# A change to a kernel

A Trainium2 kernel in raw Bass. Each change is traced through the code before it is run; then its result is given, and at the end why.

## The inputs

The reference program's inputs, by name, type and shape:

~~~text
L0_attn_X: float32 [2, 1024, 512]
L0_attn_W_in: float32 [1536, 512]
L0_attn_b_in: float32 [1536]
L0_attn_W_out: float32 [512, 512]
L0_attn_b_out: float32 [512]
L0_ffn_gate_w: float32 [512, 1536]
L0_ffn_up_w: float32 [512, 1536]
L0_ffn_down_w: float32 [1536, 512]
L0_ffn_gate_scale: float32 [1536]
L0_ffn_up_scale: float32 [1536]
L0_ffn_down_scale: float32 [512]
~~~

## The kernel

This version passes the check below. Parts that the changes do not touch are left out, as marked.

~~~python
from contextlib import ExitStack
import numpy as np
import concourse.bass as bass
from concourse import mybir
P = 128
B, S, D, I = 2, 1024, 512, 1536
KC = D // P
IB = I // P
CH = 512
NCH = B * S // CH
TPC = CH // P
NT = B * S // P
# ... lines 13 to 15 left out
IPP = KC
NPI = IB // IPP
F32 = mybir.dt.float32
F16 = mybir.dt.float16
BF16 = mybir.dt.bfloat16
U32 = mybir.dt.uint32
ALU = mybir.AluOpType
# ... lines 23 to 40 stand in the diff
          + [("down", 0, t) for t in range(TPC)] + [("out", 0, t) for t in range(TPC)]
          + [("up", 1, i) for i in range(IB)]
          + [("down", 1, t) for t in range(TPC)] + [("out", 1, t) for t in range(TPC)])
PLACE_A = {key: n for n, key in enumerate(RING_A)}
PLACE_B = {key: n for n, key in enumerate(RING_B)}
# ... lines 46 to 52 left out
def build(nc, x, w_in_t, b_qc, b_k, b_v, w_out_t, b_out, gate_w, up_w, down_w, gate_s, up_s, down_s,
          cos_f, sin_f, cos_t, sin_t, out):
    with ExitStack() as ctx:
        def sb(name, shape, dt=F32):
            return ctx.enter_context(nc.sbuf_tensor(name, shape, dt))
        def psum(name, shape, dt=F32):
            return ctx.enter_context(nc.psum_tensor(name, shape, dt))
        def sem(name):
            return ctx.enter_context(nc.semaphore(name))
        wg = sb("wg", [P, KC, I], F16)
        wu = sb("wu", [P, KC, I], F16)
        wd = sb("wd", [P, IB, D], BF16)
        wi_hi = sb("wi_hi", [P, KC, 3 * D], F16)
        wi_lo = sb("wi_lo", [P, KC, 3 * D], F16)
        wo_hi = sb("wo_hi", [P, KC, D], F16)
        wo_lo = sb("wo_lo", [P, KC, D], F16)
# ... lines 69 to 81 stand in the diff
        sint = sb("sint", [P, TPB, HALF])
        bk_row = sb("bk_row", [P, D])
# ... lines 84 to 123 stand in the diff
        asc = sb("asc", [P, 2, KC])
# ... lines 125 to 131 stand in the diff
        table_t_landed = sem("table_t_landed")
# ... lines 133 to 139 left out
        rstd_ready = sem("rstd_ready")
        xn_ready = sem("xn_ready")
        xn_hi_ready = sem("xn_hi_ready")
        xn_lo_ready = sem("xn_lo_ready")
# ... lines 144 to 149 left out
        rounded = sem("rounded")
# ... lines 151 to 158 stand in the diff
        ksq_ready = sem("ksq_ready")
# ... lines 160 to 172 left out
        down_ready = sem("down_ready")
# ... lines 174 to 187 stand in the diff
            eng.wait_ge(raw_landed[PIECE[key] % NRAW], 16 * (PIECE[key] // NRAW + 1))
        def raw_source(key):
            kind, n = key
            if kind in "qkv":
# ... lines 192 to 197 left out
            src = gate_w if kind == "g" else up_w
            return src[:, n * D:(n + 1) * D].rearrange("(k p) i -> p k i", p=P)
        def split_of(key):
            kind = key[0]
            if kind == "o":
                return wo_hi[:, :, :], wo_lo[:, :, :], 3
            c = "qkv".index(kind) * D
            return wi_hi[:, :, c:c + D], wi_lo[:, :, c:c + D], "kvq".index(kind)
        def wait_converted(eng, key):
            if key in QUANT:
                eng.wait_ge(rounded, quant_at(key, KC - 1) + 1)
            else:
                eng.wait_ge(w_lo_ready, KC * (split_of(key)[2] + 1))
        block = ctx.enter_context(nc.Block())
# ... lines 212 to 220 stand in the diff
                sp.dma_start(raw[:, n % NRAW, :, :], raw_source(PIECES[n])).then_inc(raw_landed[n % NRAW], 16)
            def load_xf(t):
                if t >= 2:
                    sp.wait_ge(out_ready, t - 1)
                sp.dma_start(xf[:, t % 2, :], x[t * P:(t + 1) * P, :]).then_inc(xf_landed[t % 2], 16)
# ... lines 226 to 236 stand in the diff
                load_x(t)
# ... lines 238 to 252 left out
        def _(pool):
            own = [0]
            def done(ins):
                own[0] += 1
                ins.then_inc(pool_done, 1)
                return own[0]
            pool.memset(ident[:, :], 0.0).then_inc(ident_zero, 1)
            pool.memset(ones[:, :], 1.0).then_inc(consts_ready, 1)
            pool.memset(mhalf[:, :], -0.5).then_inc(consts_ready, 1)
# ... lines 262 to 265 left out
            def rsqrt_var(t):
# ... lines 267 to 292 stand in the diff
            def add_kv(t):
                pool.wait_ge(kv_ready, t + 1)
                if t % TPB == 0:
                    if t:
                        pool.wait_ge(a_full, at_a("asum", 0, 0) + 1)
                    pool.tensor_copy(kv_sum[:, :], kk[:, t % 2, :]).then_inc(kv_added, 1)
                else:
                    pool.wait_ge(kv_added, t)
                    pool.tensor_tensor(kv_sum[:, :], kv_sum[:, :], kk[:, t % 2, :], ALU.add).then_inc(kv_added, 1)
# ... lines 302 to 309 stand in the diff
                c0 = (j % 2) * CH
                c, s = cosf[:, c0:c0 + CH], sinf[:, c0:c0 + CH]
                pool.wait_ge(q_ready, KC * j + 2)
                done(pool.tensor_tensor(qtmp[:, 0, :], q32[:, 0, :], c, ALU.mult))
                done(pool.tensor_tensor(qtmp[:, 1, :], q32[:, 1, :], s, ALU.mult))
                n = done(pool.tensor_tensor(qtmp[:, 2, :], q32[:, 0, :], s, ALU.mult))
                pool.wait_ge(pool_done, n)
                pool.tensor_tensor(q32[:, 0, :], qtmp[:, 0, :], qtmp[:, 1, :], ALU.subtract).then_inc(q_rotated, 1)
                pool.wait_ge(q_rotated, 2 * j + 1)
                n = done(pool.tensor_tensor(qtmp[:, 0, :], q32[:, 1, :], c, ALU.mult))
                pool.wait_ge(pool_done, n)
                pool.tensor_tensor(q32[:, 1, :], qtmp[:, 0, :], qtmp[:, 2, :], ALU.add).then_inc(q_rotated, 1)
# ... lines 322 to 370 stand in the diff
            act.dma_start(gs[:, :], gate_s).then_inc(small_landed, 16)
            act.dma_start(us[:, :], up_s).then_inc(small_landed, 16)
            act.dma_start(bq[:, :], b_qc).then_inc(small_landed, 16)
            for row, src in rows:
# ... lines 375 to 380 left out
            def xn_high(t):
                act.wait_ge(xn_ready, t + 1)
                if t >= 2:
                    act.wait_ge(turned, t - 1)
                nc.scalar.activation(xn_hl[:, t % 2, 0, :], xn[:, t % 2, :], ACT.Copy).then_inc(xn_hi_ready, 1)
            def evacuate_turned(t):
                act.wait_ge(turned, t + 1)
                c = (t % TPC) * P
# ... lines 389 to 399 stand in the diff
                    n = quant_at(key, k)
                    if n >= 3:
                        act.wait_ge(rounded, n - 2)
                    nc.scalar.activation(magic[:, n % 3, :], raw_of(key)[:, k, :], ACT.Copy, scale=MAGIC_UP)\
                        .then_inc(scaled_up, 1)
# ... lines 405 to 410 stand in the diff
            def scale_down(n):
                act.wait_ge(rounded, KC * (QUANT.index(("d", n)) + 1))
# ... lines 413 to 419 stand in the diff
                    .then_inc(ksq_ready, 1)
            def silu_gate(j, i):
                n = IB * j + i
                act.wait_ge(a_full, at_a("gate", j, i) + 1)
                if n >= 2:
                    act.wait_ge(fuse_ready, n - 1)
                nc.scalar.activation(silu_g[:, n % 2, :], ring_a[at_a("gate", j, i) % NA][:, :], ACT.Silu,
                                     scale=ngs[:, i:i + 1]).then_inc(silu_ready, 1)
            def fuse_high(j, i):
                n = IB * j + i
                act.wait_ge(fuse_ready, n + 1)
                nc.scalar.activation(fu_hi[:, i, :], fuse[:, n % 2, :], ACT.Copy).then_inc(fu_hi_ready, 1)
# ... lines 432 to 446 stand in the diff
                    nc.scalar.activation(q32[:, m, :], ring_a[a % NA][:, :], ACT.Identity, bias=bq[:, m:m + 1],
                                         scale=inv[:, SC["q"]:SC["q"] + 1]).then_inc(q_ready, 1)
            def y_high(j):
                act.wait_ge(asc_ready, j // 2 + 1)
                for m in (2, 3, 0, 1):
# ... lines 452 to 455 left out
                    nc.scalar.activation(y_hi[:, m, :], q32[:, m, :], ACT.Copy, scale=asc[:, j // 2, m:m + 1])\
                        .then_inc(y_hi_ready, 1)
            def silu_down(j):
                for t in range(j * TPC, (j + 1) * TPC):
# ... lines 460 to 495 stand in the diff
            def done(ins):
                own[0] += 1
                ins.then_inc(dve_done, 1)
                return own[0]
# ... lines 500 to 542 stand in the diff
                dve.wait_ge(scale_ready, ORD[key[0]] + 1)
                for k in range(KC):
# ... lines 545 to 564 stand in the diff
                    return wd[:, n * KC + k, :]
                return (wg if kind == "g" else wu)[:, k, n * D:(n + 1) * D]
            def quantise(key, k0, k1):
# ... lines 568 to 590 left out
            def take_k(t):
# ... lines 592 to 596 left out
                dve.scalar_tensor_tensor(kk[:, t % 2, :], ring_b[n % NB][:, :], inv[:, SC["k"]:SC["k"] + 1],
                                         bk_row[:, :], ALU.mult, ALU.add).then_inc(k_ready, 1)
            def take_v(t):
# ... lines 600 to 604 left out
                dve.scalar_tensor_tensor(vv[:, :], ring_b[n % NB][:, :], inv[:, SC["v"]:SC["v"] + 1],
# ... lines 606 to 611 stand in the diff
            def fuse_block(j, i):
                n = IB * j + i
# ... lines 614 to 618 left out
                if j == 0 and i % IPP == 0:
                    dve.wait_ge(scale_ready, ORD[f"f{i // IPP}"] + 1)
                dve.scalar_tensor_tensor(fuse[:, n % 2, :], ring_b[b % NB][:, :], nus[:, i:i + 1],
                                         silu_g[:, n % 2, :], ALU.mult, ALU.mult).then_inc(fuse_ready, 1)
            def fuse_low(j, i):
                n = IB * j + i
                dve.wait_ge(fu_hi_ready, n + 1)
                dve.tensor_tensor(fu_lo[:, i, :], fuse[:, n % 2, :], fu_hi[:, i, :], ALU.subtract)\
# ... lines 627 to 650 stand in the diff
                    b = at_b("down", j, t)
                    dve.wait_ge(b_full, b + 1)
                    if j:
                        dve.wait_ge(out_ready, j * TPC - TPC + t + 1)
# ... lines 655 to 671 stand in the diff
                    dve.scalar_tensor_tensor(y_lo[:, m, :], q32[:, m, :], asc[:, j // 2, m:m + 1], y_hi[:, m, :],
                                             ALU.mult, ALU.subtract).then_inc(y_lo_ready, 1)
            def take_out(j):
                y = SC[f"y{j // 2}"]
                for t in range(j * TPC, (j + 1) * TPC):
# ... lines 677 to 679 left out
                    if t >= 3:
# ... lines 681 to 705 stand in the diff
                        take_k(t)
                        if t % TPC:
                            times_v(t - 1)
                        take_v(t)
# ... lines 710 to 716 stand in the diff
                        take_k(t)
# ... lines 718 to 743 stand in the diff
            def fill_a(kind, j, n):
                a = at_a(kind, j, n)
# ... lines 746 to 748 left out
            def wait_a_free(a):
                b, n = divmod(a, len(RING_A))
                kind, jj, i = RING_A[n]
# ... lines 752 to 758 left out
            def wait_b_free(b):
                batch, n = divmod(b, len(RING_B))
                kind, jj, i = RING_B[n]
# ... lines 762 to 788 left out
            def kv_tile(t):
                j, c = t // TPC, (t % TPC) * P
                pe.wait_ge(xt_ready, t + 1)
                for n, w in enumerate("kv"):
                    dst = fill_b(w, j, t % TPC)
# ... lines 794 to 801 left out
            def gate_up(j):
                pe.wait_ge(xt_ready, TPC * (j + 1))
                for i in range(IB):
                    for kind, w, fill, full in (("g", wg, lambda: fill_a("gate", j, i), a_full),
                                                ("u", wu, lambda: fill_b("up", j, i), b_full)):
                        dst = fill()
                        if j == 0 and i % IPP == 0:
                            pe.wait_ge(rounded, quant_at((kind, i // IPP), KC - 1) + 1)
                        terms = []
                        for k in range(KC):
# ... lines 812 to 819 stand in the diff
                if j == 0:
                    pe.wait_ge(wd_ready, NPI)
                for t in range(TPC):
                    dst = fill_b("down", j, t)
# ... lines 824 to 828 left out
            def sum_tokens(b):
                dst = fill_a("asum", 2 * b, 0)
                pe.wait_ge(kv_added, TPB * (b + 1))
                pe.wait_ge(consts_ready, 2)
                for m in range(KC):
                    last = pe.matmul(dst[:, m:m + 1], kv_sum[:, m * P:(m + 1) * P], ones[:, :], start=True, stop=True)
                last.then_inc(a_full, 1)
            def queries(j):
                if j == 0:
                    wait_converted(pe, ("q", 0))
                for m in range(KC):
                    dst = fill_a("q", j, m)
                    terms = []
                    for k in range(KC):
                        hi, lo = wi_hi[:, k, m * P:(m + 1) * P], wi_lo[:, k, m * P:(m + 1) * P]
                        terms += [(hi, xt_hi[:, j % 2, k, :]), (hi, xt_lo[:, j % 2, k, :]), (lo, xt_hi[:, j % 2, k, :])]
                    products(dst[:, :], terms).then_inc(a_full, 1)
            def output(j):
# ... lines 847 to 850 left out
                for t in range(TPC):
                    dst = fill_b("out", j, t)
# ... lines 853 to 860 left out
            for j in range(NCH):
# ... lines 862 to 864 left out
                gate_up(j)
# ... lines 866 to 875 stand in the diff
    angle = (np.arange(S, dtype=np.float32)[:, None] * inv_freq[None, :]).astype(np.float64)
# ... lines 877 to 911 left out
~~~

## The check

Each version is built for the chip and then run in the instruction-level simulator with its race detector on. The run must end, and the outputs must be finite and agree with the reference within bounds. A version can fail by a data race, a semaphore race, a deadlock, NaN or inf, wrong values, a read of memory that it has not written, or a refusal by the build. The simulator fills memory that was never written with NaN and refuses most reads of bytes that still belong to an earlier tile.

## Change 1, to the kernel above

~~~diff
--- before.py
+++ after.py
@@ -23,18 +23,20 @@
 ACT = mybir.ActivationFunctionType
 AX_X = mybir.AxisListType.X
 RMAX = bass.bass_isa.ReduceOp.max
+RADD = bass.bass_isa.ReduceOp.add
 LN_EPS = 1e-5
 EXPONENT = 0x7F800000
 HALF_BIT = 0x00400000
 MAGIC_UP = float(2 ** 20)
 MAGIC_MIN = 1.5 * 2.0 ** 14
 TINY = 2.0 ** -60
+F16_MAX = 65504.0
 PIECES = ([("k", 0), ("v", 0)] + [(w, n) for n in range(NPI) for w in "gu"]
-          + [("d", n) for n in range(NPI)] + [("q", 0), ("o", 0)])
+          + [("q", 0)] + [("d", n) for n in range(NPI)] + [("o", 0)])
 PIECE = {key: n for n, key in enumerate(PIECES)}
 QUANT = [key for key in PIECES if key[0] in "gud"]
 NRAW = 2
-RING_A = ([("gate", 0, i) for i in range(IB)] + [("asum", 0, 0)] + [("q", 0, m) for m in range(KC)]
+RING_A = ([("gate", 0, i) for i in range(IB)] + [("q", 0, m) for m in range(KC)] + [("asum", 0, 0)]
           + [("gate", 1, i) for i in range(IB)] + [("q", 1, m) for m in range(KC)])
 RING_B = ([(w, 0, t) for t in range(TPC) for w in "kv"] + [("up", 0, i) for i in range(IB)]
           + [(w, 1, t) for t in range(TPC) for w in "kv"]
@@ -69,13 +71,14 @@
         raw = sb("raw", [P, NRAW, KC, D])
         xt_hi = sb("xt_hi", [P, 2, KC, CH], F16)
         xt_lo = sb("xt_lo", [P, 2, KC, CH], F16)
-        x_in = sb("x_in", [P, 3, D])
+        x_in = sb("x_in", [P, 4, D])
         xn = sb("xn", [P, 2, D])
         xn_hl = sb("xn_hl", [P, 2, 2, D], F16)
         bn6 = sb("bn6", [P, 2, 6])
         mv = sb("mv", [P, NT, 2])
         veps = sb("veps", [P, NT])
         rstd = sb("rstd", [P, NT])
+        shift = sb("shift", [P, NT])
         cosf = sb("cosf", [P, S])
         sinf = sb("sinf", [P, S])
         cost = sb("cost", [P, TPB, HALF])
@@ -84,40 +87,46 @@
         bv_row = sb("bv_row", [P, D])
         bo_row = sb("bo_row", [P, D])
         ds_row = sb("ds_row", [P, D])
-        kk = sb("kk", [P, 2, D])
+        kv_or_y = sb("kv_or_y", [P, 4, D])
+        kk = kv_or_y[:, 0:2, :]
+        vv = kv_or_y[:, 2, :]
+        square = kv_or_y[:, 3, :]
+        y_halves = kv_or_y[:, :, :].rearrange("p a e -> p (a e)").bitcast(F16)
+        y_hi = y_halves[:, 0:KC * CH].rearrange("p (m t) -> p m t", m=KC)
+        y_lo = y_halves[:, KC * CH:2 * KC * CH].rearrange("p (m t) -> p m t", m=KC)
         kcos = sb("kcos", [P, 2, HALF])
         ksin = sb("ksin", [P, 2, HALF])
-        vv = sb("vv", [P, D])
         ksq = sb("ksq", [P, NT])
         krn = sb("krn", [P, NT])
         kv_sum = sb("kv_sum", [P, D])
-        big = sb("big", [P, 2 * IB * CH], F16)
-        fu_hi = big[:, 0:IB * CH].rearrange("p (i t) -> p i t", i=IB)
-        fu_lo = big[:, IB * CH:2 * IB * CH].rearrange("p (i t) -> p i t", i=IB)
-        q32 = big[:, 0:2 * KC * CH].bitcast(F32).rearrange("p (m t) -> p m t", m=KC)
-        qtmp = big[:, 8 * CH:14 * CH].bitcast(F32).rearrange("p (m t) -> p m t", m=3)
-        y_hi = big[:, 14 * CH:18 * CH].rearrange("p (m t) -> p m t", m=KC)
-        y_lo = big[:, 18 * CH:22 * CH].rearrange("p (m t) -> p m t", m=KC)
+        fu_hi = sb("fu_hi", [P, IB, CH], F16)
+        fu_lo = sb("fu_lo", [P, IB, CH], F16)
+        q32 = raw[:, 0, :, :]
+        qtmp = raw[:, 1, 0:3, :]
         silu_g = sb("silu_g", [P, 2, CH])
         fuse = sb("fuse", [P, 2, CH])
         gg = sb("gg", [P, TPC, D])
         yy = sb("yy", [P, 3, D])
         magic = yy
-        square = sb("square", [P, D])
         xf = sb("xf", [P, 2, D])
         xb = sb("xb", [P, 2, D])
         msum = xb
         ident = sb("ident", [P, P], F16)
         ones = sb("ones", [P, 1])
-        mhalf = sb("mhalf", [P, 1])
+        mhalf = sb("mhalf", [P, 2])
         gs = sb("gs", [P, IB])
         ngs = sb("ngs", [P, IB])
         us = sb("us", [P, IB])
         nus = sb("nus", [P, IB])
         bq = sb("bq", [P, KC])
-        mx = sb("mx", [P, 24])
-        mr = sb("mr", [P, 24])
-        pw = sb("pw", [P, 24])
+        ssq = sb("ssq", [P, 13, KC])
+        ssqp = sb("ssqp", [P, 13])
+        norm2 = sb("norm2", [P, 13])
+        rnorm = sb("rnorm", [P, 13])
+        mx = sb("mx", [P, 8])
+        mr = sb("mr", [P, 8])
+        room = sb("room", [P, 2])
+        qmax = sb("qmax", [P, 2])
         inv = sb("inv", [P, 16])
         scl = sb("scl", [P, 16])
         asum = sb("asum", [P, 2, KC])
@@ -125,7 +134,7 @@
         ring_a = [psum(f"ring_a{n}", [P, 512]) for n in range(NA)]
         ring_b = [psum(f"ring_b{n}", [P, 512]) for n in range(NB)]
         turn = [psum(f"turn{n}", [P, 2, KC, P], F16) for n in range(2)]
-        x_landed = [sem(f"x_landed{n}") for n in range(3)]
+        x_landed = [sem(f"x_landed{n}") for n in range(4)]
         xf_landed = [sem(f"xf_landed{n}") for n in range(2)]
         raw_landed = [sem(f"raw_landed{n}") for n in range(NRAW)]
         small_landed = sem("small_landed")
@@ -151,8 +160,12 @@
         w_hi_ready = sem("w_hi_ready")
         w_lo_ready = sem("w_lo_ready")
         wd_ready = sem("wd_ready")
+        squares_ready = sem("squares_ready")
+        ssqp_ready = sem("ssqp_ready")
+        rnorm_ready = sem("rnorm_ready")
         part_max = sem("part_max")
         all_max = sem("all_max")
+        x_shifted = sem("x_shifted")
         scale_ready = sem("scale_ready")
         k_rotated = sem("k_rotated")
         k_ready = sem("k_ready")
@@ -174,14 +187,18 @@
         g_ready = sem("g_ready")
         xb_ready = sem("xb_ready")
         y_ready = sem("y_ready")
+        yg_ready = sem("yg_ready")
         out_ready = sem("out_ready")
         dve_done = sem("dve_done")
         pool_done = sem("pool_done")
-        MAXIMA = [("k", 0, 1), ("v", 1, 1), ("f0", 2, 4), ("f1", 6, 4), ("f2", 10, 4), ("q", 14, 2), ("o", 16, 1),
-                  ("a0", 17, 1), ("a1", 18, 1)]
+        NORMS = [("k", [("k", 0)]), ("v", [("v", 0)])] + [(f"f{n}", [("g", n), ("u", n)]) for n in range(NPI)] \
+            + [("q", [("q", 0)]), ("o", [("o", 0)])]
+        ORD = {name: n for n, (name, _) in enumerate(NORMS)}
+        MAXIMA = [("scales", 0, 3), ("a0", 3, 1), ("a1", 4, 1)]
         COL = {name: first for name, first, _ in MAXIMA}
-        ORD = {name: n for n, (name, _, _) in enumerate(MAXIMA)}
+        MORD = {name: n for n, (name, _, _) in enumerate(MAXIMA)}
         SC = {"k": 0, "v": 1, "f0": 2, "f1": 3, "f2": 4, "q": 5, "o": 6, "y0": 7, "y1": 8}
+        SUMMED = [key for _, pieces in NORMS for key in pieces]
         def raw_of(key):
             return raw[:, PIECE[key] % NRAW, :, :]
         def wait_raw(eng, key):
@@ -212,9 +229,9 @@
         @block.sync
         def _(sp):
             def load_x(t):
-                if t >= 3:
-                    sp.wait_ge(xn_ready, t - 2)
-                sp.dma_start(x_in[:, t % 3, :], x[t * P:(t + 1) * P, :]).then_inc(x_landed[t % 3], 16)
+                if t >= 4:
+                    sp.wait_ge(xn_ready, t - 3)
+                sp.dma_start(x_in[:, t % 4, :], x[t * P:(t + 1) * P, :]).then_inc(x_landed[t % 4], 16)
             def load_piece(n):
                 if n >= NRAW:
                     wait_converted(sp, PIECES[n - NRAW])
@@ -226,11 +243,10 @@
             def store(t):
                 sp.wait_ge(out_ready, t + 1)
                 sp.dma_start(out[t * P:(t + 1) * P, :], yy[:, t % 3, :]).then_inc(out_stored[t % 3], 16)
-            for t in range(3):
+            for t in range(4):
                 load_x(t)
             for n in range(2):
                 load_piece(n)
-            load_x(3)
             for n in range(2, 4):
                 load_piece(n)
             for t in range(4, 8):
@@ -267,26 +283,51 @@
                 pool.wait_ge(stats_ready, t + 1)
                 n = done(pool.tensor_scalar(veps[:, t:t + 1], mv[:, t, 1:2], LN_EPS, 1.0, ALU.add, ALU.mult))
                 pool.wait_ge(pool_done, n)
-                pool.tensor_tensor(rstd[:, t:t + 1], veps[:, t:t + 1], mhalf[:, :], ALU.pow).then_inc(rstd_ready, 1)
+                pool.tensor_tensor(rstd[:, t:t + 1], veps[:, t:t + 1], mhalf[:, 0:1], ALU.pow).then_inc(rstd_ready, 1)
+            def xn_low(t):
+                pool.wait_ge(xn_hi_ready, t + 1)
+                pool.tensor_tensor(xn_hl[:, t % 2, 1, :], xn[:, t % 2, :], xn_hl[:, t % 2, 0, :], ALU.subtract)\
+                    .then_inc(xn_lo_ready, 1)
+                pool.wait_ge(rstd_ready, t + 1)
+                done(pool.tensor_scalar(shift[:, t:t + 1], mv[:, t, 0:1], rstd[:, t:t + 1], -1.0, ALU.mult, ALU.mult))
+            def norm_step(j, step):
+                if step < TPC:
+                    rsqrt_var(j * TPC + step)
+                if 1 <= step:
+                    xn_low(j * TPC + step - 1)
+            def norms(name):
+                pieces = NORMS[ORD[name]][1]
+                c, n = PIECE[pieces[0]], len(pieces)
+                cols = slice(c, c + n)
+                pool.wait_ge(ssqp_ready, ORD[name] + 1)
+                m = done(pool.partition_all_reduce(norm2[:, cols], ssqp[:, cols], P, RADD))
+                pool.wait_ge(pool_done, m)
+                more = (1.25, 3.0) if n == 2 else (1.0, TINY)
+                m = done(pool.tensor_scalar(norm2[:, cols], norm2[:, cols], more[0], more[1], ALU.mult, ALU.add))
+                pool.wait_ge(pool_done, m)
+                pool.tensor_tensor(rnorm[:, cols], norm2[:, cols], mhalf[:, 0:n], ALU.pow).then_inc(rnorm_ready, 1)
             def maximum(name):
-                c, n = COL[name], MAXIMA[ORD[name]][2]
-                pool.wait_ge(part_max, ORD[name] + 1)
+                c, n = COL[name], MAXIMA[MORD[name]][2]
+                pool.wait_ge(part_max, MORD[name] + 1)
                 pool.partition_all_reduce(mr[:, c:c + n], mx[:, c:c + n], P, RMAX).then_inc(all_max, 1)
             def rotate_k(t):
                 if t == 0:
                     pool.wait_ge(table_t_landed, 32)
+                else:
+                    pool.wait_ge(k_rotated, 2 * t)
                 pool.wait_ge(k_ready, t + 1)
                 k = kk[:, t % 2, 0:ROT].rearrange("p (a f) -> p a f", a=2)
                 c, s = cost[:, t % TPB, :], sint[:, t % TPB, :]
                 for a in range(2):
                     done(pool.tensor_tensor(kcos[:, a, :], k[:, a, :], c, ALU.mult))
                     n = done(pool.tensor_tensor(ksin[:, a, :], k[:, a, :], s, ALU.mult))
+                norm_k(t)
                 pool.wait_ge(pool_done, n)
                 pool.tensor_tensor(k[:, 0, :], kcos[:, 0, :], ksin[:, 1, :], ALU.subtract).then_inc(k_rotated, 1)
                 pool.tensor_tensor(k[:, 1, :], kcos[:, 1, :], ksin[:, 0, :], ALU.add).then_inc(k_rotated, 1)
             def norm_k(t):
                 pool.wait_ge(ksq_ready, t + 1)
-                n = done(pool.tensor_tensor(krn[:, t:t + 1], ksq[:, t:t + 1], mhalf[:, :], ALU.pow))
+                n = done(pool.tensor_tensor(krn[:, t:t + 1], ksq[:, t:t + 1], mhalf[:, 0:1], ALU.pow))
                 pool.wait_ge(pool_done, n)
                 pool.tensor_scalar(krn[:, t:t + 1], krn[:, t:t + 1], 1e12, 0.0, ALU.min, ALU.max)\
                     .then_inc(krn_ready, 1)
@@ -302,8 +343,9 @@
             def kv(j):
                 for t in range(j * TPC, (j + 1) * TPC):
                     rotate_k(t)
-                    norm_k(t)
-                    add_kv(t)
+                    if t % TPC:
+                        add_kv(t - 1)
+                add_kv(t)
             def rotate_q(j):
                 if j == 0:
                     pool.wait_ge(table_f_landed, 32)
@@ -322,49 +364,43 @@
             def residual(t):
                 if t == 0:
                     pool.wait_ge(small_landed, 16 * 7)
-                pool.wait_ge(xf_landed[t % 2], 16 * (t // 2 + 1))
-                if t >= 2:
-                    pool.wait_ge(y_ready, t - 1)
-                n = done(pool.tensor_scalar(xb[:, t % 2, :], xf[:, t % 2, :], mv[:, t, 0:1], rstd[:, t:t + 1],
-                                            ALU.subtract, ALU.mult))
-                pool.wait_ge(pool_done, n)
+                pool.wait_ge(x_shifted, t + 1)
                 pool.tensor_tensor(xb[:, t % 2, :], xb[:, t % 2, :], bo_row[:, :], ALU.add).then_inc(xb_ready, 1)
             def finish(t):
-                pool.wait_ge(y_ready, t + 1)
-                pool.wait_ge(g_ready, t + 1)
-                n = done(pool.tensor_tensor(yy[:, t % 3, :], yy[:, t % 3, :], gg[:, t % TPC, :], ALU.mult))
-                pool.wait_ge(pool_done, n)
+                pool.wait_ge(yg_ready, t + 1)
                 pool.tensor_tensor(yy[:, t % 3, :], yy[:, t % 3, :], xf[:, t % 2, :], ALU.add).then_inc(out_ready, 1)
-            for t in range(TPC - 1):
-                rsqrt_var(t)
-            maximum("k")
-            rsqrt_var(TPC - 1)
-            maximum("v")
-            maximum("f0")
+            for step in range(TPC + 1):
+                norm_step(0, step)
+                if step == 2:
+                    norms("k")
+            norms("v")
+            maximum("scales")
+            norms("f0")
             for j in range(NCH):
                 if j % 2 == 0:
                     kv(j)
+                if j == 0:
+                    norms("f1")
                 if j + 1 < NCH:
-                    for t in range((j + 1) * TPC, (j + 2) * TPC):
-                        rsqrt_var(t)
-                        if j == 0 and t == 5:
-                            maximum("f1")
-                        if j == 0 and t == 7:
-                            maximum("f2")
+                    for step in range(TPC + 1):
+                        norm_step(j + 1, step)
+                if j == 0:
+                    norms("f2")
                 if j % 2 == 0:
                     kv(j + 1)
                 if j == 0:
-                    maximum("q")
-                    maximum("o")
+                    norms("q")
+                    norms("o")
+                rotate_q(j)
                 if j % 2 == 0:
                     maximum(f"a{j // 2}")
-                rotate_q(j)
                 first = j * TPC
                 residual(first)
+                residual(first + 1)
                 for t in range(first, first + TPC):
-                    if t + 1 < first + TPC:
-                        residual(t + 1)
                     finish(t)
+                    if t + 2 < first + TPC:
+                        residual(t + 2)
         @block.scalar
         def _(act):
             rows = ((bk_row, b_k), (bv_row, b_v), (ds_row, down_s), (bo_row, b_out))
@@ -389,11 +425,16 @@
                 nc.scalar.activation(xt_hi[:, (t // TPC) % 2, :, c:c + P], turn[t % 2][:, 0, :, :], ACT.Copy)
                 nc.scalar.activation(xt_lo[:, (t // TPC) % 2, :, c:c + P], turn[t % 2][:, 1, :, :], ACT.Copy)\
                     .then_inc(xt_ready, 1)
-            def norm_step(j, step):
-                if 1 <= step < TPC + 1:
-                    xn_high(j * TPC + step - 1)
-                if 3 <= step < TPC + 3:
-                    evacuate_turned(j * TPC + step - 3)
+            def sum_squares(key):
+                wait_raw(act, key)
+                kind, n = key
+                if kind in "gu":
+                    dst = (wg if kind == "g" else wu)[:, :, n * D:(n + 1) * D]
+                else:
+                    dst = split_of(key)[0]
+                for k in range(KC):
+                    nc.scalar.activation(dst[:, k, :], raw_of(key)[:, k, :], ACT.Square,
+                                         accum_out=ssq[:, PIECE[key], k:k + 1]).then_inc(squares_ready, 1)
             def scale_up(key, k0, k1):
                 wait_raw(act, key)
                 for k in range(k0, k1):
@@ -405,6 +446,7 @@
             def weight_high(key, col):
                 hi, _, _ = split_of(key)
                 act.wait_ge(scale_ready, col + 1)
+                act.wait_ge(squares_ready, KC * (SUMMED.index(key) + 1))
                 for k in range(KC):
                     nc.scalar.activation(hi[:, k, :], raw_of(key)[:, k, :], ACT.Copy,
                                          scale=scl[:, SC[key[0]]:SC[key[0]] + 1]).then_inc(w_hi_ready, 1)
@@ -413,7 +455,7 @@
                 nc.scalar.activation(wd[:, n * KC:(n + 1) * KC, :], wd[:, n * KC:(n + 1) * KC, :], ACT.Copy,
                                      scale=inv[:, SC[f"f{n}"]:SC[f"f{n}"] + 1]).then_inc(wd_ready, 1)
             def square_k(t):
-                act.wait_ge(k_rotated, 2 * (t + 1))
+                act.wait_ge(k_ready, t + 1)
                 if t:
                     act.wait_ge(ksq_ready, t)
                 nc.scalar.activation(square[:, :], kk[:, t % 2, :], ACT.Square, accum_out=ksq[:, t:t + 1])\
@@ -432,15 +474,31 @@
             def gate_up(j):
                 for i in range(IB):
                     silu_gate(j, i)
+                    if i:
+                        fuse_high(j, i - 1)
                     if j == 0 and i < IB - IPP:
                         key = ("gu"[(i % IPP) // 2], i // IPP + 1)
+                        if i % IPP == 0:
+                            sum_squares(key)
+                        if i % IPP == 1:
+                            sum_squares(("u", key[1]))
                         scale_up(key, 2 * (i % 2), 2 * (i % 2) + 2)
-                    if i:
-                        fuse_high(j, i - 1)
-                    if j + 1 < NCH and 1 <= i <= TPC + 3:
-                        norm_step(j + 1, i - 1)
+                    if j + 1 < NCH:
+                        if 2 <= i < 2 + TPC:
+                            xn_high((j + 1) * TPC + i - 2)
+                        if 6 <= i < 6 + TPC:
+                            evacuate_turned((j + 1) * TPC + i - 6)
                 fuse_high(j, IB - 1)
+            def shift_x(t):
+                act.wait_ge(xf_landed[t % 2], 16 * (t // 2 + 1))
+                if t >= 2:
+                    act.wait_ge(y_ready, t - 1)
+                nc.scalar.activation(xb[:, t % 2, :], xf[:, t % 2, :], ACT.Identity, bias=shift[:, t:t + 1],
+                                     scale=rstd[:, t:t + 1]).then_inc(x_shifted, 1)
             def take_q(j):
+                if j == 0:
+                    for kind in (("d", NPI - 1), ("o", 0)):
+                        wait_converted(act, kind)
                 for m in range(KC):
                     a = at_a("q", j, m)
                     act.wait_ge(a_full, a + 1)
@@ -460,36 +518,52 @@
                     act.wait_ge(down_ready, t + 1)
                     nc.scalar.activation(gg[:, t % TPC, :], gg[:, t % TPC, :], ACT.Silu, scale=-1.0)\
                         .then_inc(g_ready, 1)
-            for step in range(TPC + 3):
-                norm_step(0, step)
-                if step == 3:
-                    weight_high(("k", 0), ORD["k"])
+            xn_high(0)
+            sum_squares(("k", 0))
+            for t in range(1, TPC):
+                xn_high(t)
+                evacuate_turned(t - 1)
+            weight_high(("k", 0), ORD["k"])
+            evacuate_turned(TPC - 1)
+            sum_squares(("v", 0))
             weight_high(("v", 0), ORD["v"])
+            sum_squares(("g", 0))
+            scale_up(("g", 0), 0, 2)
+            sum_squares(("u", 0))
             for j in range(NCH):
                 if j % 2 == 0:
                     for t in range(j * TPC, (j + 1) * TPC):
+                        square_k(t)
                         if j == 0:
-                            key = ("gu"[t // 2], 0)
-                            scale_up(key, 2 * (t % 2), 2 * (t % 2) + 2)
+                            if t < 3:
+                                key = ("gu"[(t + 1) // 2], 0)
+                                scale_up(key, 2 * ((t + 1) % 2), 2 * ((t + 1) % 2) + 2)
+                gate_up(j)
+                if j % 2 == 0:
+                    for t in range((j + 1) * TPC, (j + 2) * TPC):
                         square_k(t)
-                gate_up(j)
-                if j % 2 == 0:
-                    for t in range((j + 1) * TPC, (j + 2) * TPC):
-                        if j == 0 and t < 4 + NPI:
-                            scale_up(("d", t - 4), 0, KC)
-                            scale_down(t - 4)
-                        square_k(t)
-                if j == 0:
-                    weight_high(("q", 0), ORD["q"])
+                        if j == 0:
+                            if t == TPC:
+                                sum_squares(("q", 0))
+                                weight_high(("q", 0), ORD["q"])
+                            else:
+                                scale_up(("d", t - TPC - 1), 0, KC)
+                                scale_down(t - TPC - 1)
+                if j == 0:
+                    sum_squares(("o", 0))
                     weight_high(("o", 0), ORD["o"])
-                silu_down(j)
+                take_q(j)
                 if j % 2 == 0:
                     a = at_a("asum", j, 0)
                     act.wait_ge(a_full, a + 1)
                     nc.scalar.activation(asum[:, j // 2, :], ring_a[a % NA][:, 0:KC], ACT.Copy)\
                         .then_inc(asum_ready, 1)
-                take_q(j)
                 y_high(j)
+                for t in range(2):
+                    shift_x(j * TPC + t)
+                silu_down(j)
+                for t in range(2, TPC):
+                    shift_x(j * TPC + t)
         @block.vector
         def _(dve):
             own = [0]
@@ -500,43 +574,34 @@
             def then(ins):
                 dve.wait_ge(dve_done, done(ins))
             def statistics(t):
-                dve.wait_ge(x_landed[t % 3], 16 * (t // 3 + 1))
-                then(dve.bn_stats(bn6[:, t % 2, :], x_in[:, t % 3, :]))
+                dve.wait_ge(x_landed[t % 4], 16 * (t // 4 + 1))
+                then(dve.bn_stats(bn6[:, t % 2, :], x_in[:, t % 4, :]))
                 dve.bn_aggr(mv[:, t, :], bn6[:, t % 2, :]).then_inc(stats_ready, 1)
             def normalise(t):
                 dve.wait_ge(rstd_ready, t + 1)
                 dve.wait_ge(stats_ready, t + 1)
-                dve.tensor_scalar(xn[:, t % 2, :], x_in[:, t % 3, :], mv[:, t, 0:1], rstd[:, t:t + 1],
+                if t >= 2:
+                    dve.wait_ge(xn_lo_ready, t - 1)
+                dve.tensor_scalar(xn[:, t % 2, :], x_in[:, t % 4, :], mv[:, t, 0:1], rstd[:, t:t + 1],
                                   ALU.subtract, ALU.mult).then_inc(xn_ready, 1)
-            def xn_low(t):
-                dve.wait_ge(xn_hi_ready, t + 1)
-                dve.tensor_tensor(xn_hl[:, t % 2, 1, :], xn[:, t % 2, :], xn_hl[:, t % 2, 0, :], ALU.subtract)\
-                    .then_inc(xn_lo_ready, 1)
             def norm_step(j, step):
                 if step < TPC:
                     statistics(j * TPC + step)
-                if 2 <= step < TPC + 2:
-                    xn_low(j * TPC + step - 2)
                 if 1 <= step < TPC + 1:
                     normalise(j * TPC + step - 1)
-            def largest(key, col):
-                wait_raw(dve, key)
-                return dve.tensor_reduce(mx[:, col:col + 1], raw_of(key).rearrange("p k e -> p (k e)"), AX_X,
-                                         ALU.max, apply_absolute_value=True)
-            def powers(name):
-                c, n = COL[name], MAXIMA[ORD[name]][2]
-                dve.wait_ge(all_max, ORD[name] + 1)
-                then(dve.tensor_scalar(pw[:, c:c + n], mr[:, c:c + n], TINY, None, ALU.max))
-                then(dve.tensor_scalar(pw[:, c:c + n].bitcast(U32), pw[:, c:c + n].bitcast(U32), EXPONENT, None,
-                                       ALU.bitwise_and))
-                return pw[:, c:c + n]
-            def set_scale(name, source, factor):
-                c = SC[name]
-                then(dve.tensor_scalar(inv[:, c:c + 1], source, factor, None, ALU.mult))
-                return dve.reciprocal(scl[:, c:c + 1], inv[:, c:c + 1])
+            def add_squares(name):
+                pieces = NORMS[ORD[name]][1]
+                c, n = PIECE[pieces[0]], len(pieces)
+                dve.wait_ge(squares_ready, KC * (SUMMED.index(pieces[-1]) + 1))
+                dve.tensor_reduce(ssqp[:, c:c + n], ssq[:, c:c + n, :], AX_X, ALU.add).then_inc(ssqp_ready, 1)
+            def power_of(ap):
+                then(dve.tensor_scalar(ap.bitcast(U32), ap.bitcast(U32), EXPONENT, None, ALU.bitwise_and))
             def piece_scale(kind):
-                p = powers(kind)
-                set_scale(kind, p[:, 0:1], 2.0 ** -14).then_inc(scale_ready, 1)
+                c, r = SC[kind], rnorm[:, PIECE[(kind, 0)]:PIECE[(kind, 0)] + 1]
+                dve.wait_ge(rnorm_ready, ORD[kind] + 1)
+                power_of(r)
+                then(dve.tensor_scalar(scl[:, c:c + 1], r, 2.0 ** 15, None, ALU.mult))
+                dve.reciprocal(inv[:, c:c + 1], scl[:, c:c + 1]).then_inc(scale_ready, 1)
             def weight_low(key):
                 _, lo, n = split_of(key)
                 hi, _, _ = split_of(key)
@@ -545,20 +610,27 @@
                     dve.wait_ge(w_hi_ready, KC * n + k + 1)
                     dve.scalar_tensor_tensor(lo[:, k, :], raw_of(key)[:, k, :], scl[:, SC[key[0]]:SC[key[0]] + 1],
                                              hi[:, k, :], ALU.mult, ALU.subtract).then_inc(w_lo_ready, 1)
+            def small_maxima():
+                for c, src in enumerate((gs, us, bq)):
+                    ins = dve.tensor_reduce(mx[:, c:c + 1], src[:, :], AX_X, ALU.max, apply_absolute_value=True)
+                    if c < 2:
+                        done(ins)
+                dve.wait_ge(dve_done, own[0])
+                ins.then_inc(part_max, 1)
+            def ffn_room():
+                dve.wait_ge(all_max, MORD["scales"] + 1)
+                then(dve.tensor_tensor(room[:, 0:1], mr[:, 0:1], mr[:, 1:2], ALU.mult))
+                then(dve.tensor_scalar(room[:, 0:1], room[:, 0:1], TINY, D / (F16_MAX * 0.99), ALU.max, ALU.mult))
+                then(dve.reciprocal(room[:, 1:2], room[:, 0:1]))
             def ffn_scale(n):
-                c = COL[f"f{n}"]
-                powers(f"f{n}")
-                then(dve.tensor_tensor(pw[:, c:c + 2], pw[:, c:c + 2], pw[:, c + 2:c + 4], ALU.mult))
-                then(dve.tensor_tensor(pw[:, c:c + 1], pw[:, c:c + 1], pw[:, c + 1:c + 2], ALU.mult))
-                then(set_scale(f"f{n}", pw[:, c:c + 1], 2.0 ** 7))
+                c, r = SC[f"f{n}"], PIECE[("g", n)]
+                dve.wait_ge(rnorm_ready, ORD[f"f{n}"] + 1)
+                then(dve.scalar_tensor_tensor(scl[:, c:c + 1], rnorm[:, r:r + 1], room[:, 1:2], rnorm[:, r + 1:r + 2],
+                                              ALU.mult, ALU.mult))
+                power_of(scl[:, c:c + 1])
+                then(dve.reciprocal(inv[:, c:c + 1], scl[:, c:c + 1]))
                 dve.tensor_scalar(nus[:, n * IPP:(n + 1) * IPP], us[:, n * IPP:(n + 1) * IPP],
-                                  scl[:, SC[f"f{n}"]:SC[f"f{n}"] + 1], -1.0, ALU.mult, ALU.mult)\
-                    .then_inc(scale_ready, 1)
-            def small_maxima(n):
-                c = COL[f"f{n}"]
-                for col, src in ((c + 2, gs), (c + 3, us)):
-                    done(dve.tensor_reduce(mx[:, col:col + 1], src[:, n * IPP:(n + 1) * IPP], AX_X, ALU.max,
-                                           apply_absolute_value=True))
+                                  scl[:, c:c + 1], -1.0, ALU.mult, ALU.mult).then_inc(scale_ready, 1)
             def quantised(key, k):
                 kind, n = key
                 if kind == "d":
@@ -606,6 +678,7 @@
                                          bv_row[:, :], ALU.mult, ALU.add).then_inc(v_ready, 1)
             def times_v(t):
                 dve.wait_ge(krn_ready, t + 1)
+                dve.wait_ge(k_rotated, 2 * (t + 1))
                 dve.wait_ge(v_ready, t + 1)
                 dve.scalar_tensor_tensor(kk[:, t % 2, :], kk[:, t % 2, :], krn[:, t:t + 1], vv[:, :],
                                          ALU.mult, ALU.mult).then_inc(kv_ready, 1)
@@ -627,24 +700,18 @@
                     .then_inc(fu_lo_ready, 1)
             def gate_up(j):
                 for i in range(IB):
-                    if j == 0 and i == 0:
-                        small_maxima(1)
-                    if j == 0 and i % IPP == 0 and i // IPP + 1 < NPI:
-                        n = i // IPP + 1
-                        done(largest(("g", n), COL[f"f{n}"]))
-                        largest(("u", n), COL[f"f{n}"] + 1).then_inc(part_max, 1)
-                        if n + 1 < NPI:
-                            small_maxima(n + 1)
                     if j == 0 and i < IB - IPP:
                         key = ("gu"[(i % IPP) // 2], i // IPP + 1)
                         quantise(key, 2 * (i % 2), 2 * (i % 2) + 2)
+                        if i % IPP == 1:
+                            add_squares(f"f{key[1]}")
                         if i % IPP == 3:
-                            ffn_scale(i // IPP + 1)
+                            ffn_scale(key[1])
                     if i:
                         fuse_low(j, i - 1)
                     fuse_block(j, i)
-                    if j + 1 < NCH and 1 <= i <= TPC + 3:
-                        norm_step(j + 1, i - 1)
+                    if j + 1 < NCH and i < TPC + 1:
+                        norm_step(j + 1, i)
                 fuse_low(j, IB - 1)
             def take_down(j):
                 for t in range(TPC):
@@ -655,17 +722,23 @@
                     dve.tensor_tensor(gg[:, t, :], ring_b[b % NB][:, :], ds_row[:, :], ALU.mult)\
                         .then_inc(down_ready, 1)
             def scale_a(b):
-                c = COL[f"a{b}"]
+                c, y = COL[f"a{b}"], SC[f"y{b}"]
                 dve.wait_ge(asum_ready, b + 1)
                 dve.tensor_reduce(mx[:, c:c + 1], asum[:, b, :], AX_X, ALU.max, apply_absolute_value=True)\
                     .then_inc(part_max, 1)
-                p = powers(f"a{b}")
-                y = SC[f"y{b}"]
-                then(dve.tensor_tensor(pw[:, c:c + 1], p, pw[:, COL["q"] + 1:COL["q"] + 2], ALU.mult))
-                then(set_scale(f"y{b}", pw[:, c:c + 1], 2.0 ** -13))
+                dve.wait_ge(all_max, MORD[f"a{b}"] + 1)
+                then(dve.tensor_scalar(mr[:, c:c + 1], mr[:, c:c + 1], TINY, qmax[:, 1:2], ALU.max, ALU.mult))
+                then(dve.reciprocal(scl[:, y:y + 1], mr[:, c:c + 1]))
+                power_of(scl[:, y:y + 1])
                 dve.tensor_scalar(asc[:, b, :], asum[:, b, :], scl[:, y:y + 1], None, ALU.mult)\
                     .then_inc(asc_ready, 1)
+                then(dve.reciprocal(inv[:, y:y + 1], scl[:, y:y + 1]))
                 then(dve.tensor_tensor(inv[:, y:y + 1], inv[:, y:y + 1], inv[:, SC["o"]:SC["o"] + 1], ALU.mult))
+            def q_bound():
+                c = SC["q"]
+                then(dve.tensor_scalar(qmax[:, 0:1], inv[:, c:c + 1], 32.0, TINY, ALU.mult, ALU.add))
+                then(dve.scalar_tensor_tensor(qmax[:, 1:2], mr[:, 2:3], 2.0 ** -14, qmax[:, 0:1],
+                                              ALU.mult, ALU.add))
             def y_low(j):
                 for n, m in enumerate((2, 3, 0, 1)):
                     dve.wait_ge(y_hi_ready, KC * j + n + 1)
@@ -681,25 +754,24 @@
                         dve.wait_ge(out_stored[t % 3], 16 * (t // 3))
                     dve.scalar_tensor_tensor(yy[:, t % 3, :], ring_b[b % NB][:, :], inv[:, y:y + 1],
                                              xb[:, t % 2, :], ALU.mult, ALU.add).then_inc(y_ready, 1)
-            def split_piece(kind, col):
-                largest((kind, 0), col).then_inc(part_max, 1)
-                piece_scale(kind)
-                weight_low((kind, 0))
-            for step in range(2):
-                norm_step(0, step)
-            largest(("k", 0), COL["k"]).then_inc(part_max, 1)
+                    dve.wait_ge(y_ready, t + 1)
+                    dve.wait_ge(g_ready, t + 1)
+                    dve.tensor_tensor(yy[:, t % 3, :], yy[:, t % 3, :], gg[:, t % TPC, :], ALU.mult)\
+                        .then_inc(yg_ready, 1)
+            norm_step(0, 0)
+            norm_step(0, 1)
+            add_squares("k")
             norm_step(0, 2)
             piece_scale("k")
-            for step in range(3, TPC + 2):
-                norm_step(0, step)
+            norm_step(0, 3)
+            norm_step(0, 4)
             weight_low(("k", 0))
             dve.wait_ge(small_landed, 16 * 7)
             then(dve.tensor_scalar(ngs[:, :], gs[:, :], -1.0, None, ALU.mult))
-            split_piece("v", COL["v"])
-            small_maxima(0)
-            done(largest(("g", 0), COL["f0"]))
-            largest(("u", 0), COL["f0"] + 1).then_inc(part_max, 1)
-            ffn_scale(0)
+            add_squares("v")
+            small_maxima()
+            piece_scale("v")
+            weight_low(("v", 0))
             for j in range(NCH):
                 if j % 2 == 0:
                     for t in range(j * TPC, (j + 1) * TPC):
@@ -710,7 +782,12 @@
                         if j == 0:
                             key = ("gu"[t // 2], 0)
                             quantise(key, 2 * (t % 2), 2 * (t % 2) + 2)
+                            if t == 0:
+                                add_squares("f0")
                     times_v(t)
+                if j == 0:
+                    ffn_room()
+                    ffn_scale(0)
                 gate_up(j)
                 if j % 2 == 0:
                     for t in range((j + 1) * TPC, (j + 2) * TPC):
@@ -718,26 +795,23 @@
                         if t % TPC:
                             times_v(t - 1)
                         take_v(t)
-                        if j == 0 and t < 4 + NPI:
-                            quantise(("d", t - 4), 0, KC)
+                        if j == 0:
+                            if t == TPC:
+                                add_squares("q")
+                                piece_scale("q")
+                                q_bound()
+                                weight_low(("q", 0))
+                            else:
+                                quantise(("d", t - TPC - 1), 0, KC)
                     times_v(t)
                 if j == 0:
-                    done(dve.tensor_reduce(mx[:, COL["q"] + 1:COL["q"] + 2], bq[:, :], AX_X, ALU.max,
-                                           apply_absolute_value=True))
-                    largest(("q", 0), COL["q"]).then_inc(part_max, 1)
-                    powers("q")
-                    c = COL["q"]
-                    set_scale("q", pw[:, c:c + 1], 2.0 ** -14).then_inc(scale_ready, 1)
-                    then(dve.scalar_tensor_tensor(pw[:, c + 1:c + 2], pw[:, c:c + 1], 2.0 * D, mr[:, c + 1:c + 2],
-                                                  ALU.mult, ALU.add))
-                    then(dve.tensor_scalar(pw[:, c + 1:c + 2].bitcast(U32), pw[:, c + 1:c + 2].bitcast(U32),
-                                           EXPONENT, None, ALU.bitwise_and))
-                    weight_low(("q", 0))
-                    split_piece("o", COL["o"])
-                take_down(j)
+                    add_squares("o")
+                    piece_scale("o")
+                    weight_low(("o", 0))
                 if j % 2 == 0:
                     scale_a(j // 2)
                 y_low(j)
+                take_down(j)
                 take_out(j)
         @block.tensor
         def _(pe):
@@ -812,8 +886,8 @@
                             wk = w[:, k, i * P:(i + 1) * P]
                             terms += [(wk, xt_hi[:, j % 2, k, :]), (wk, xt_lo[:, j % 2, k, :])]
                         products(dst[:, :], terms).then_inc(full, 1)
-                    if j + 1 < NCH and 4 <= i < 4 + TPC:
-                        transposes((j + 1) * TPC + i - 4)
+                    if j + 1 < NCH and 5 <= i < 5 + TPC:
+                        transposes((j + 1) * TPC + i - 5)
             def down(j):
                 pe.wait_ge(fu_lo_ready, IB * (j + 1))
                 pe.wait_ge(fu_hi_ready, IB * (j + 1))
@@ -866,10 +940,10 @@
                 if j % 2 == 0:
                     for t in range((j + 1) * TPC, (j + 2) * TPC):
                         kv_tile(t)
+                queries(j)
+                if j % 2 == 0:
+                    sum_tokens(j // 2)
                 down(j)
-                if j % 2 == 0:
-                    sum_tokens(j // 2)
-                queries(j)
                 output(j)
 def rotation_tables():
     inv_freq = (1.0 / (10000.0 ** (np.arange(0, ROT, 2, dtype=np.float64) / ROT))).astype(np.float32)
~~~

### Trace

1. The diff, hunk by hunk.
 - Constants: RADD and F16_MAX are added, `("q", 0)` moves ahead of the d pieces, and RING_A puts q before asum.
 - Buffers: x_in gets 4 slots and shift is new. `kv_or_y` holds kk, vv, square, y_hi and y_lo. fu_hi and fu_lo stand alone, q32/qtmp lie in raw, and mhalf is [P, 2]. ssq, ssqp, norm2, rnorm, room and qmax are new.
 - Semaphores: x_landed x4, squares_ready, ssqp_ready, rnorm_ready, x_shifted, yg_ready. Tables: NORMS, ORD, MAXIMA, MORD, SUMMED.
 - Sync: x loads run four deep.
 - Pool: xn_low, norms, an earlier norm_k, a delayed add_kv, a new residual/finish and a new main order.
 - Scalar: sum_squares, square_k on k_ready, shift_x, a new order, take_q before silu_down.
 - Vector: add_squares, piece_scale, small_maxima, ffn_room, ffn_scale, q_bound, and q handled inside the second k/v loop.
 - Tensor: transposes start at i = 5; queries and sum_tokens precede down.

2. Sizes: `kv_or_y` is 4*512*4 = 8192 bytes. y_hi takes the first 4*512*2 = 4096 (kk) and y_lo the last 4096 (vv, square). Can y_hi(0) overwrite a live kk? y_high waits asc_ready, which follows asum_ready, then the asum matmuls, then `kv_added >= 8`, so the last kk reader is done. Does take_k(8) overwrite y of j = 1? take_out(1) precedes it on Vector and consumes the output matmuls of that j. Both directions close.

3. q32 in raw slot 0 and qtmp in slot 1: the final pieces are d2 = 11 (slot 1) and o = 12 (slot 0). take_q(0) waits `wait_converted` for both, rounded through d2 and w_lo_ready 16. No later piece is loaded. Closed.

4. sum_squares writes scratch squares into wg/wu/wi_hi/wo_hi. For k, v, q and o, weight_high waits `squares_ready` before overwriting. For g and u, Vector overwrites after scaled_up, incremented by activations issued later on Scalar; the Trainium skill's PSUM page calls the Scalar queue strict FIFO. The SUMMED order k v g0 u0 g1 u1 g2 u2 q o equals Scalar's order, so the counts 4..40 agree. Closed.

5. The k path: square_k(t) reads kk after `k_ready >= t+1`, and rotation could overwrite that read. `norm_k(t)` waits `ksq_ready >= t+1` before the two rotating writes, and times_v waits `k_rotated >= 2(t+1)`. Closed.

6. Prologue run. Vector: stats 0, stats 1, normalise 0, add_squares k (squares_ready 4), stats 2, normalise 1, piece_scale k (rnorm_ready 1). Pool: rsqrt 0, rsqrt 1, xn_low 0, rsqrt 2, xn_low 1, norms k. xn_low 1 needs normalise 1 and xn_high(1), both issued ahead of any blocked wait. Then v: ssqp_ready 2, rnorm_ready 2, part_max 1. f0: add_squares at t = 0 is reached after take_k(0), take_v(0) and the first quantise; Pool's norms f0 precedes kv(0). No cycle here.

7. gate_up(0), first and middle trips. At i = 1 Vector adds f1 squares (squares_ready 24), Scalar having done u1 at i = 1. Pool's norms f1 stands after kv(0) and before rsqrt 4, and normalise(4) is at the end of i = 1. Is there a cycle at xn_high(6), Scalar i = 4, which waits `turned >= 5`? That comes from transposes(4) on Tensor at i = 5, whose ring slots were released by blocks Scalar and Vector have already handled, at any ring depth of two or more. At i = 7 ffn_scale(2) waits rnorm_ready 5; Pool reaches norms f2 after xn_low(7), fed by xn_high(7) at i = 5. It runs through.

8. The second k/v loop at j = 0. Vector, with t from 4 to 7: take_k(t), times_v(t-1) if `t % TPC`, take_v(t), then for j == 0:
   `if t == TPC: add_squares("q") ; piece_scale("q") ; q_bound() ; weight_low(("q", 0))`.
 piece_scale("q") runs `dve.wait_ge(rnorm_ready, ORD[kind] + 1)`. ORD is k0 v1 f0 2 f1 3 f2 4 q5 o6, so it waits for 6. This sits in trip t = 4, before take_k(5). Who makes the sixth increment?

9. rnorm_ready is incremented only in `norms`. Pool's order for j = 0 is kv(0), norms("f1"), norm steps of j = 1, norms("f2"), `kv(j + 1)`, and then norms("q"), norms("o"). After norms("f2") the count is 5. The sixth comes only after the whole of kv(1).

10. kv(1) by hand. t = 4: rotate_k(4) waits k_ready 5, given by take_k(4); norm_k(4) waits ksq_ready 5, given by Scalar's square_k(4), issued before its q work. Since 4 % 4 = 0, there is no add_kv. t = 5: rotate_k(5) waits `k_rotated >= 10`, met by rotate_k(4), then `pool.wait_ge(k_ready, 6)`.

11. k_ready's sixth increment is take_k(5) on Vector. Vector is held in trip t = 4 at rnorm_ready >= 6. Pool stands at k_ready >= 6 with rnorm_ready at 5. Each needs the other's next instruction.

12. Could another engine break it? k_ready appears as an increment only in take_k, and rnorm_ready only in norms. Scalar does sum_squares(q), then weight_high(q) waits scale_ready 6, itself behind piece_scale("q"). It is a third party stuck, not a helper. Before the change the q maximum stood after Vector's loop over t = 4..7, matching Pool's `maximum("q")` after kv(1); only Vector's side has moved inside.

13. Remaining places, briefly. PE's queries, sum_tokens, down match RING_A's q, asum and RING_B's down. scale_ready increments follow ORD. shift_x reads shift, written by Pool's xn_low well before. None of these is reached before the stop at tile 5.

14. Weighing: the wait cycle between Vector (rnorm_ready 6) and Pool (k_ready 6) does not depend on timing; it occurs on every schedule during j = 0, before any output is stored. No race or illegal operand was found earlier. The forecast is a deadlock in the second k/v loop of the first chunk.

Verdict before the run: it deadlocks (chance of passing: 3 in 100).

### Result

The version deadlocked.

~~~text
DeadlockException: Deadlock detected!
simulate(): machine quiescent with 53 timeline(s) still parked — deadlock:
  core 0 I-1863: parked on SemWait { wait: SyncWait { sync_type: semaphore, id: 135, ant_name: Some("rnorm_ready"), wait_mode: sem_ge_imm, wait_value: Some(6), wait_reg: None }, receive_overhead_ns: 7 }
  core 0 I-3091: parked on SemWait { wait: SyncWait { sync_type: semaphore, id: 141, ant_name: Some("k_ready"), wait_mode: sem_ge_imm, wait_value: Some(6), wait_reg: None }, receive_overhead_ns: 29 }
[cut]
~~~

## Trying a fix

Steps 8 to 11 already found this deadlock: the wait on `rnorm_ready` for 6 is Vector's `piece_scale("q")`, and Pool's `rotate_k(5)` waits on `k_ready` for 6. The rest is cut. Pool must run `norms("q")` before `kv(1)`; `q_bound` also lacks a wait on `scale_ready` before reading `inv`.

~~~diff
--- before.py
+++ after.py
@@ -387,8 +387,8 @@
                 if j == 0:
                     norms("f2")
+                    norms("q")
                 if j % 2 == 0:
                     kv(j + 1)
                 if j == 0:
-                    norms("q")
                     norms("o")
                 rotate_q(j)
@@ -737,4 +737,5 @@
             def q_bound():
                 c = SC["q"]
+                dve.wait_ge(scale_ready, ORD["q"] + 1)
                 then(dve.tensor_scalar(qmax[:, 0:1], inv[:, c:c + 1], 32.0, TINY, ALU.mult, ALU.add))
                 then(dve.scalar_tensor_tensor(qmax[:, 1:2], mr[:, 2:3], 2.0 ** -14, qmax[:, 0:1],
~~~

`norms("q")` needs `ssqp_ready` 6, which Vector gives after `take_k(4)` and `take_v(4)`; Scalar's q squares need only `k_ready` 5. Neither needs `kv(1)`, so the cycle opens and the order of NORMS stays. The added `scale_ready` wait for 6 is met by the reciprocal just issued and orders its write to `inv` before the read. The remaining risk lies in code after tile 5, never reached before, and in left-out waits. Chance of passing: 77 in 100.

The patched version passed the check.

The run confirms that the two hunks together pass; it was not made on a chip. Moving `norms("q")` cures the deadlock and keeps the q work inside the second k/v loop. The wait in `q_bound` was not tested alone, so the pass does not prove that it was needed. Given up: Pool now waits for q's squares before it starts `kv(1)`. The text before the run says that Pool must run `norms("q")` before `kv(1)`; by the printed code it need only come before the wait of `rotate_k(5)`. Besides `k_ready` 5, the q squares also wait for the raw piece of q, whose load is ordered in left-out lines. Putting Vector's q block back after its loop would not be enough alone: Scalar's `weight_high(("q", 0), ORD["q"])` would wait for `scale_ready` 6 ahead of `square_k(5)`, while Vector's `times_v(5)` needs what follows from `square_k(5)`.

## Why change 1 failed

The rule comes from the code: each queue runs its waits in program order, and a cycle across two queues cannot clear. Before the change, Vector asked for q's scale only after its own loop over tiles 4 to 7, so Pool's `kv(j + 1)` had all its k tiles.

A chip would hang too: the Trainium skill's page on debugging hangs names unsatisfiable semaphore waits as a cause (not run).

The trace in hindsight. The forecast was right; steps 8 to 11 decided it.
Step 12, "only Vector's side has moved inside": Scalar's q work moved into its loop as well.
Step 7 leans on a ring depth that is left out; the result settles that the run got past it.
Step 13, "None of these is reached before the stop at tile 5": the `scale_ready` increments for k to f2 and the writes of `shift` for tiles 0 to 7 come before the stop.
Steps 13 and 14 missed that `q_bound` reads `inv` right after `dve.reciprocal(inv[:, c:c + 1], scl[:, c:c + 1])` with no wait on it. The Trainium skill's VectorE page says that queue order does not make such a read safe. The patched version adds that wait; no run tested the gap alone.

To carry over. When a change moves a wait into one engine's per-tile loop, check whether the engine that must raise it does so before it waits, in its own queue, for anything that the first engine gives only after the moved wait. Follow every engine whose wait moved, not only one pair. Check also that a new reader directly behind a producer on Vector has a wait that covers that producer, or an explicit drain, before it.
